# A change to a kernel

A Trainium2 kernel in raw Bass. Each change is traced through the code before it is run; then its result is given, and at the end why.

## The inputs

From the reference program:

~~~python
kernel_name = 'mk_xattn_ffn_d1_seqx_r2_07dc6f'
~~~

The reference program's inputs, by name, type and shape:

~~~text
x: float32 [4, 2048, 512]
ctx_1024: float32 [4, 154, 512]
mask_SxS2_ik0: int32 [2048, 154]
L0_xattn_Wq: float32 [16, 512, 32]
L0_xattn_Wk: float32 [16, 512, 32]
L0_xattn_Wv: float32 [16, 512, 32]
L0_xattn_Wo: float32 [512, 512]
L0_ffn_W1: float32 [512, 2048]
L0_ffn_b1: float32 [2048]
L0_ffn_A1: float32 [3, 512, 8]
L0_ffn_B1: float32 [3, 8, 2048]
L0_ffn_R1: float32 [512, 3]
L0_ffn_W2: float32 [2048, 512]
L0_ffn_b2: float32 [512]
L0_ffn_A2: float32 [3, 2048, 8]
L0_ffn_B2: float32 [3, 8, 512]
L0_ffn_R2: float32 [2048, 3]
~~~

## The kernel

This version passes the check below. Parts that the changes do not touch are left out, as marked.

~~~python
from contextlib import ExitStack
import concourse.bass as bass
from concourse import mybir
F32 = mybir.dt.float32
F32R = mybir.dt.float32r
I32 = mybir.dt.int32
ALU = mybir.AluOpType
ACT = mybir.ActivationFunctionType
AX = mybir.AxisListType
P = 128
B, S, D = 4, 2048, 512
KEYS, H = 154, 16
DK = D // H
# ... lines 14 to 16 left out
C = D // P
G = C
HG = P // DK
HALF = P // 2
LEFT = KEYS - P
TILE = 512
SUB = TILE // P
TILES = B * S // TILE
TILES_B = S // TILE
UNITS = G * SUB
PAIR = 2 * KEYS
ER = E * R
FC = F // P
MASKED = -3.0e38
Q = 32
# ... lines 32 to 35 left out
HI, LO = 0, 1
PARTS = ((HI, HI), (HI, LO), (LO, HI))
def raw(ap):
    return ap.bitcast(F32)
def held(engine, value):
    return value if isinstance(value, int) else engine.to_reg(value)
class Banks:
    def __init__(self, nc, stack):
        self.bank = [stack.enter_context(nc.psum_tensor(f"bank{i}", [P, 512], F32)) for i in range(8)]
    def __getitem__(self, i):
        return self.bank[i]
def prepare(nc, sem, banks, ident, sum_parts, wq, wo, ar, b2s, ctx, Wq, Wk, Wv, Wo, lora, k_parts, v_parts, b1_parts):
    A1, B1, R1, b1, A2, B2, R2, b2 = lora
    with ExitStack() as stack:
        def sb(name, shape, dt):
            return stack.enter_context(nc.sbuf_tensor(name, shape, dt))
# ... lines 52 to 84 left out
        def result(u):
            bank = banks[u % 8]
# ... lines 87 to 103 left out
        with nc.Block() as block:
            @block.sync
            def _(sp):
                sp.dma_start(ctx_main[:, :, :], ctx[:, 0:P, :].rearrange("b k d -> k b d")).then_inc(ctx_loaded, 16)
                for b in range(B):
                    sp.dma_start(ctx_left[b * LEFT:(b + 1) * LEFT, :], ctx[b, P:KEYS, :]).then_inc(ctx_loaded, 16)
# ... lines 110 to 114 left out
                for c0, n, A, Rt in ((0, C, A1, R1), (C, FC, A2, R2)):
                    for e in range(E):
                        sp.dma_start(ar_raw[:, c0:c0 + n, e * R:(e + 1) * R],
                                     A[e, :, :].rearrange("(c p) r -> p c r", p=P)).then_inc(lora_loaded, 16)
# ... lines 119 to 129 left out
                for i in (HI, LO):
                    for b in range(B):
                        sp.dma_start(k_parts[i, b, :, :, :], raw(k_out[:, i, :, b, :])).then_inc(parts_stored, 16)
                sp.wait_ge(bank_lo, USES)
                for i in (HI, LO):
                    sp.dma_start(v_parts[i, :, 0:P, :].rearrange("b k d -> k b d"),
                                 raw(v_out[:, :, i, :])).then_inc(parts_stored, 16)
                    for b in range(B):
                        sp.dma_start(v_parts[i, b, P:KEYS, :],
                                     raw(vl_out[b * LEFT:(b + 1) * LEFT, i, :])).then_inc(parts_stored, 16)
                sp.wait_ge(lora_lo, 2)
                sp.dma_start(b1_parts, raw(b1s[:, :])).then_inc(parts_stored, 16)
                sp.wait_ge(parts_stored, 16 * (2 * B + 2 + 2 * B + 1))
            @block.tensor
            def _(pe):
# ... lines 145 to 169 left out
                for g in range(G):
                    for b in range(0, B, 2):
                        u = K0 + 2 * g + b // 2
                        free(u)
                        for n, (c, (i, j)) in enumerate((c, ij) for c in range(C) for ij in PARTS):
# ... lines 175 to 179 left out
                for b in range(B + 1):
# ... lines 181 to 183 left out
                    for n, (c, (i, j)) in enumerate((c, ij) for c in range(C) for ij in PARTS):
                        keys = ctxT[:, i, c, b, 0:P] if b < B else ctxT_left[:, i, c, :]
                        last = pe.matmul(banks[u % 8][0:rows, :], keys, wv[:, j, c, :],
# ... lines 187 to 189 left out
            def _(act):
# ... lines 191 to 194 left out
                for u in range(USES):
                    for n in WEIGHT_BEFORE.get(u, ()):
                        src, dst, loaded = weights[n]
                        act.wait_ge(loaded, 16 * C)
                        nc.scalar.activation(dst[:, HI, :, :], src[:, :, :], ACT.Copy).then_inc(weight_hi, 1)
                    psum, parts = result(u)
                    act.wait_ge(bank_full, u + 1)
                    nc.scalar.activation(parts[HI], psum, ACT.Copy).then_inc(bank_hi, 1)
# ... lines 203 to 208 left out
            def _(dve):
                for u in range(USES):
                    for n in WEIGHT_BEFORE.get(u, ()):
                        src, dst, loaded = weights[n]
                        dve.wait_ge(weight_hi, n + 1)
                        nc.vector.tensor_tensor(dst[:, LO, :, :], src[:, :, :], raw(dst[:, HI, :, :]),
# ... lines 215 to 217 left out
                    nc.vector.tensor_tensor(parts[LO], psum, raw(parts[HI]), ALU.subtract).then_inc(bank_lo, 1)
                dve.wait_ge(lora_hi, 3)
                nc.vector.tensor_tensor(ar[:, :, Q:Q + AR], ar_raw[:, :, :], raw(ar[:, :, 0:AR]),
                                        ALU.subtract).then_inc(lora_lo, 1)
                for t, cols in ((b1s, slice(0, F)), (b2s, slice(F, F + D))):
                    nc.vector.tensor_tensor(t[Q:2 * Q, :], b_raw[Q:2 * Q, cols], raw(t[Q:2 * Q, :]),
                                            ALU.subtract).then_inc(lora_lo, 1)
            @block.gpsimd
            def _(pool):
# ... lines 227 to 232 left out
                nc.gpsimd.memset(b_raw[:, :], 0.0).then_inc(lora_zero, 1)
                nc.gpsimd.memset(raw(ar[:, :, :]), 0.0).then_inc(lora_zero, 1)
                nc.gpsimd.affine_select(out=sum_parts[:, :], in_=sum_parts[:, :], compare_op=ALU.not_equal,
                                        fill=1.0, base=0, pattern=[[-1, AR]], channel_multiplier=1).then_inc(ident_zero, 1)
                pool.wait_ge(ident_zero, 3)
                nc.gpsimd.affine_select(out=sum_parts[:, :], in_=sum_parts[:, :], compare_op=ALU.not_equal,
                                        fill=1.0, base=-Q, pattern=[[-1, AR]], channel_multiplier=1).then_inc(ident_zero, 1)
                pool.wait_ge(bank_lo, C + 1)
                for i in (HI, LO):
                    for c in range(C):
                        last = nc.gpsimd.tensor_copy(
# ... lines 244 to 269 stand in the diff
    "steady": STEADY,
    "last": {n: [x for x in l if x[1] <= 0] for n, l in STEADY.items()},
    "after": AFTER,
}
def two_bank_plan():
# ... lines 275 to 284 stand in the diff
    return turns
def attention(nc, sem, banks, ident, wq, wo, x, mask, k_parts, v_parts, x1):
    with ExitStack() as stack:
        def sb(name, shape, dt):
            return stack.enter_context(nc.sbuf_tensor(name, shape, dt))
        keys = sb("keys", [P, 2, G, 2, PAIR], F32R)
        vals = sb("vals", [P, 2, G, HG, P], F32R)
        vals_left = sb("vals_left", [HG * LEFT, 2, G, P], F32R)
        xn = sb("xn", [P, SUB, D], F32)
        xres = sb("xres", [P, SUB, D], F32)
# ... lines 295 to 302 stand in the diff
        normed = sb("normed", [P, 4, HG * KEYS], F32)
        pT = sb("pT", [P, 2, 2, HG, TILE], F32R)
        pT_left = sb("pT_left", [HG * LEFT, 2, 2, TILE], F32R)
        oT = sb("oT", [P, 2, G, TILE], F32R)
        top = sb("top", [P, 2, HG], F32)
        neg_top = sb("neg_top", [P, 2, HG], F32)
        total = sb("total", [P, 2, HG], F32)
        inv_total = sb("inv_total", [P, 2, HG], F32)
        stats = sb("stats", [P, SUB, 6], F32)
        moments = sb("moments", [P, SUB, 2], F32)
        var_eps = sb("var_eps", [P, SUB], F32)
        minus_half = sb("minus_half", [P, SUB], F32)
        rstd = sb("rstd", [P, SUB], F32)
        score_bank = (banks[0], banks[1])
        p_bank = (banks[2], banks[3])
        left_bank = banks[4]
        pv_bank = banks[5]
        two_banks = (banks[6], banks[7])
# ... lines 321 to 329 stand in the diff
        x_normed = sem("x_normed")
        scores_full = sem("scores_full")
        scores_read = sem("scores_read")
        neg_done = sem("neg_done")
        exp_done = sem("exp_done")
        inv_done = sem("inv_done")
        probs_normed = sem("probs_normed")
        p_full, p_hi, p_lo = sem("p_full"), sem("p_hi"), sem("p_lo")
        left_hi, left_lo = sem("left_hi"), sem("left_lo")
        full = {k: sem(f"{k}_full") for k in ("A", "Q", "Y", "PV")}
        hi = {k: sem(f"{k}_hi") for k in ("A", "Q", "PV")}
        lo = {k: sem(f"{k}_lo") for k in ("A", "Q", "PV")}
        y_added = sem("y_added")
        def count(t, i):
            return t * 4 + (i + 1)
        def units(t, n):
            return t * UNITS + (n + 1)
        turns = two_bank_plan()
        x_rows = x.rearrange("b (t s p) d -> (b t) p s d", s=SUB, p=P)
        x1_rows = x1.rearrange("(t s p) d -> t p s d", s=SUB, p=P)
        mask_rows = mask.rearrange("(t s p) k -> t p s k", s=SUB, p=P)
        def walk(kind, t, step, engine_is_pe=False):
            plan = PLANS[kind]
            steps = range({"before": 1, "after": LAG + 1}.get(kind, STEPS))
            for n in steps:
                found = plan.get(n, ()) if kind == "before" or engine_is_pe else plan.get(n - 1, ())
                if kind == "before" or (kind == "after" and n == LAG):
                    late = None
                elif kind == "after":
                    late = (t, UNITS - LAG + n)
                elif n >= LAG:
# ... lines 361 to 367 stand in the diff
            with engine.Fori(1, TILES - 1) as t:
                tile("steady", t)
            tile("last", TILES - 1)
            tile("after", TILES - 1)
# ... lines 372 to 384 stand in the diff
                            cols = slice(h * DK, (h + 1) * DK)
                            v = v_parts[i, b, :, :].rearrange("k (g c) -> k g c", g=G)
                            sp.dma_start(raw(vals[:, i, :, h, cols]), v[0:P, :, cols]).then_inc(vals_loaded, 16)
# ... lines 388 to 404 stand in the diff
                        sp.wait_ge(bias_done, value)
                        sp.dma_start(mask_in[:, :, :], mask_rows[(tb + 2) % TILES_B]).then_inc(mask_loaded, 16)
                    if new_batch is not None:
                        value = held(sp, count(t, G - 1))
                        sp.wait_ge(ready, 3)
                        sp.wait_ge(full["PV"], value)
                        load_vals(new_batch)
                    for s in range(SUB):
                        value = held(sp, count(t, s))
                        sp.wait_ge(ready, 3)
                        sp.wait_ge(y_added, value)
                        sp.dma_start(x1_rows[t, :, s, :], xres[:, s, :]).then_inc(x1_stored, 16)
                    value = held(sp, (t + 1) * 16 * SUB)
                    sp.wait_ge(ready, 3)
                    sp.wait_ge(x1_stored, value)
# ... lines 420 to 426 stand in the diff
                sp.wait_ge(bias_done, 1)
                sp.dma_start(mask_in[:, :, :], mask_rows[1]).then_inc(mask_loaded, 16)
                with sp.Fori(0, B - 1) as b:
                    for tb in range(TILES_B):
                        traffic(b * TILES_B + tb, tb, new_batch=b + 1 if tb == TILES_B - 1 else None)
                for tb in range(TILES_B):
                    traffic((B - 1) * TILES_B + tb, tb, ahead=tb < TILES_B - 2)
            @block.tensor
            def _(pe):
                def score(t, n):
# ... lines 437 to 444 stand in the diff
                        for j in (HI, LO):
                            last = pe.matmul(score_bank[p][:, 0:PAIR], qT[:, g % 2, p, s * P:(s + 1) * P],
                                             keys[:, j, g, p, :], start=(j == HI), stop=(j == LO))
                    last.then_inc(scores_full, 1)
                def transpose_probs(t, n):
                    g, s = n // SUB, n % SUB
                    early = isinstance(t, int) and t == 0
                    pe.wait_ge(probs_normed, units(t, n))
                    if not (early and n < 2):
                        pe.wait_ge(p_lo, units(t, n - 2))
                    if s == 0 and not (early and g == 0):
                        pe.wait_ge(left_lo, count(t, g - 1))
                    for h in range(HG):
                        pe.transpose(p_bank[n % 2][:, h * P:(h + 1) * P],
# ... lines 459 to 504 stand in the diff
                            score(t, n)
                        if late is not None:
                            transpose_probs(*late)
                        for s in stages:
                            stage(kind, *s)
                    walk(kind, t, step, engine_is_pe=True)
                all_tiles(pe, tile)
            @block.scalar
            def _(act):
                def split(psum, part, wait, value, done):
                    act.wait_ge(wait, value)
                    nc.scalar.activation(part, psum, ACT.Copy).then_inc(done, 1)
                def exps(t, n):
                    act.wait_ge(neg_done, units(t, n))
                    if not (isinstance(t, int) and t == 0 and n < 2):
                        act.wait_ge(probs_normed, units(t, n - 2))
                    for h in range(HG):
                        last = nc.scalar.activation(probs[:, n % 2, h, :], scores[:, n % 2, h, :], ACT.Exp,
                                                    bias=neg_top[:, n % 2, h:h + 1],
                                                    accum_out=total[:, n % 2, h:h + 1])
                    last.then_inc(exp_done, 1)
                def probs_hi(t, n):
                    g, s = n // SUB, n % SUB
                    if s == 0 and not (isinstance(t, int) and t == 0 and g < 2):
                        act.wait_ge(full["PV"], count(t, g - 2))
                    split(p_bank[n % 2][:, :].rearrange("p (h k) -> p h k", h=HG),
                          pT[:, g % 2, HI, :, s * P:(s + 1) * P], p_full, units(t, n), p_hi)
                    if s == SUB - 1:
# ... lines 533 to 539 stand in the diff
                                split(two_banks[turns[kind, rel][0]][:, :], xnT[:, HI, i, :],
                                      full[what], count(tt, i), hi[what])
                            elif what == "Q":
                                bank = two_banks[turns[kind, rel][0]]
                                act.wait_ge(full[what], count(tt, i))
                                nc.scalar.activation(qT[0:HALF, i % 2, 0, :], bank[0:HALF, :], ACT.Copy)
                                nc.scalar.activation(qT[HALF:P, i % 2, 1, :], bank[HALF:P, :],
                                                     ACT.Copy).then_inc(hi[what], 1)
                        if late is not None:
                            probs_hi(*late)
                        if kind in ("first", "steady", "last"):
                            exps(t, n)
                    walk(kind, t, step)
                all_tiles(act, tile)
            @block.vector
            def _(dve):
                zeros = nc.vector.memset(raw(keys[:, :, :, :, :]), 0.0)
                zeros.then_inc(ready, 1)
                nc.vector.memset(minus_half[:, :], -0.5).then_inc(ready, 1)
# ... lines 559 to 597 stand in the diff
                def probs_lo(t, n):
                    g, s = n // SUB, n % SUB
                    split(p_bank[n % 2][:, :].rearrange("p (h k) -> p h k", h=HG),
                          [pT[:, g % 2, i, :, s * P:(s + 1) * P] for i in (HI, LO)], p_hi, units(t, n), p_lo)
                    if s == SUB - 1:
                        split(left_bank[0:HG * LEFT, :], [pT_left[:, g % 2, i, :] for i in (HI, LO)],
                              left_hi, count(t, g), left_lo)
                def row_stats(t, s):
                    if s == 0:
                        dve.wait_ge(x_loaded, (t + 1) * 16)
                    nc.vector.bn_stats(stats[:, s, :], xn[:, s, :]).then_inc(stats_step, 1)
                    first_step = held(dve, t * (2 * SUB) + (2 * s + 1))
                    dve.wait_ge(ready, 3)
                    dve.wait_ge(stats_step, first_step)
                    nc.vector.bn_aggr(moments[:, s, :], stats[:, s, :]).then_inc(stats_step, 1)
                    if s == SUB - 1:
                        dve.wait_ge(stats_step, (t + 1) * (2 * SUB))
                        nc.vector.tensor_scalar(var_eps[:, :], moments[:, :, 1], EPS, None,
                                                ALU.add).then_inc(var_done, 1)
# ... lines 617 to 629 stand in the diff
                                dve.wait_ge(full[what], count(tt, i))
                                nc.vector.tensor_tensor(xres[:, i, :], two_banks[turns[kind, rel][0]][:, :],
                                                        xres[:, i, :], ALU.add).then_inc(y_added, 1)
                            elif what == "PV":
                                split(pv_bank[:, :], [oT[:, j, i, :] for j in (HI, LO)],
                                      hi[what], count(tt, i), lo[what])
                            elif what == "A":
                                split(two_banks[turns[kind, rel][0]][:, :], [xnT[:, j, i, :] for j in (HI, LO)],
                                      hi[what], count(tt, i), lo[what])
                            else:
                                bank = two_banks[turns[kind, rel][0]]
                                dve.wait_ge(hi[what], count(tt, i))
                                nc.vector.tensor_tensor(qT[HALF:P, i % 2, 0, :], bank[0:HALF, :],
                                                        raw(qT[0:HALF, i % 2, 0, :]), ALU.subtract)
                                nc.vector.tensor_tensor(qT[0:HALF, i % 2, 1, :], bank[HALF:P, :],
                                                        raw(qT[HALF:P, i % 2, 1, :]), ALU.subtract).then_inc(lo[what], 1)
                        if kind in ("first", "steady", "last") and n > 0:
                            invert(t, n - 1)
                        if late is not None:
# ... lines 649 to 654 stand in the diff
                all_tiles(dve, tile)
            @block.gpsimd
            def _(pool):
                nc.gpsimd.memset(raw(vals[:, :, :, :, :]), 0.0)
                nc.gpsimd.memset(raw(vals_left[:, :, :, :]), 0.0).then_inc(ready, 1)
                def layer_norm(t, s):
                    if s == 0:
                        pool.wait_ge(var_done, t + 1)
                        nc.gpsimd.tensor_tensor(rstd[:, :], var_eps[:, :], minus_half[:, :],
                                                ALU.pow).then_inc(rstd_done, 1)
                        tile_rstd = held(pool, t + 1)
                        pool.wait_ge(ready, 3)
                        pool.wait_ge(rstd_done, tile_rstd)
                    last = nc.gpsimd.tensor_scalar(xn[:, s, :], xn[:, s, :], moments[:, s, 0:1],
                                                   rstd[:, s:s + 1], ALU.subtract, ALU.mult)
                    if s == SUB - 1:
                        last.then_inc(x_normed, 1)
                def normalise(t, n):
                    pool.wait_ge(inv_done, units(t, n))
                    if not (isinstance(t, int) and t == 0 and n < 4):
                        pool.wait_ge(p_full, units(t, n - 4))
                    inv = inv_total[:, n % 2, :].unsqueeze(2)
                    for a, b, c in ((0, P, 0), (P, KEYS, HG * P)):
                        last = nc.gpsimd.tensor_tensor(
                            normed[:, n % 4, c:c + HG * (b - a)].rearrange("p (h k) -> p h k", h=HG),
                            probs[:, n % 2, :, a:b], inv.to_broadcast([P, HG, b - a]), ALU.mult)
                    last.then_inc(probs_normed, 1)
                def tile(kind, t):
                    if kind == "before":
                        for s in range(SUB):
                            layer_norm(0, s)
                    if kind not in ("first", "steady", "last"):
                        return
                    for n in range(UNITS):
# ... lines 689 to 692 left out
def ffn(nc, sem, banks, ident, sum_parts, ar, b2s, W1, W2, b1_parts, x1, out):
    with ExitStack() as stack:
        def sb(name, shape, dt):
            return stack.enter_context(nc.sbuf_tensor(name, shape, dt))
# ... lines 697 to 701 left out
        xnT = sb("ffn_xnT", [P, 2, 2, C, TILE], F32R)
        hid = sb("hid", [P, 2, 2, TILE], F32R)
        z_rows = sb("z_rows", [2 * Q, TILE], F32)
# ... lines 705 to 711 left out
        zs = sb("zs", [P, SUB, 3, Q], F32R)
# ... lines 713 to 721 left out
        ready = sem("ffn_ready")
# ... lines 723 to 736 left out
        y_full, y_added = sem("y_full"), sem("ffn_y_added")
# ... lines 738 to 743 left out
        def nth(kind, layer, t):
            if layer == 0:
                return 1 if kind == "before" else t * 2
# ... lines 747 to 757 left out
            tile("first", 0, 0)
            with engine.Fori(0, (TILES - 2) // 2) as pair:
                tile("steady", pair * 2 + 1, 1)
                tile("steady", pair * 2 + 2, 0)
            tile("last", TILES - 1, 1)
        with nc.Block() as block:
            @block.sync
            def _(sp):
                def load_x(t, s):
                    if not (isinstance(t, int) and t == 0 and s < 2):
                        value = held(sp, subs(t, s - 2))
                        sp.wait_ge(ready, 3)
                        sp.wait_ge(x_full, value)
                    sp.dma_start(xin[:, s % 2, :], x1_rows[t, :, s, :]).then_inc(xin_loaded[s % 2], 16)
                def tile(kind, t, parity):
# ... lines 773 to 775 left out
                    if kind != "first":
                        for s in range(SUB):
                            value = held(sp, subs(t - 1, s))
                            sp.wait_ge(ready, 3)
                            sp.wait_ge(y_added, value)
                            sp.dma_start(out_rows[t - 1, :, s, :], xres[:, s, :]).then_inc(stored, 16)
                        value = held(sp, t * (16 * SUB))
                        sp.wait_ge(ready, 3)
                        sp.wait_ge(stored, value)
# ... lines 785 to 789 left out
                def before():
                    load_x(0, 0)
                    load_x(0, 1)
                    for j in range(FC):
# ... lines 794 to 805 left out
                        if j == 0:
                            sp.dma_start(raw(b1s[:, :]), b1_parts).then_inc(b1s_loaded, 16)
                    sp.wait_ge(w_lo, 2 * FC)
                all_tiles(sp, before, tile)
                for s in range(SUB):
                    sp.wait_ge(y_added, subs(TILES - 1, s))
# ... lines 812 to 814 left out
            def _(pe):
# ... lines 816 to 863 left out
                def f2(t, j):
# ... lines 865 to 868 left out
                    for s in range(SUB):
                        if j == 0 and not early:
                            pe.wait_ge(y_added, subs(t - 1, s))
# ... lines 872 to 884 left out
                def before():
# ... lines 886 to 920 left out
            def _(act):
                def split_w(j):
# ... lines 923 to 927 left out
                    nc.scalar.activation(w2[:, HI, j, :], xres[:, 2 + j % 2, :], ACT.Copy).then_inc(w_hi, 1)
# ... lines 929 to 932 left out
                def copy_z(layer, n):
                    act.wait_ge(z_full, n)
                    nc.scalar.activation(z_rows[:, :], z_bank[layer][0:2 * Q, :], ACT.Copy).then_inc(z_copied, 1)
# ... lines 936 to 941 left out
                def relu(t, j):
                    act.wait_ge(f1_full, blocks(t, j))
                    nc.scalar.activation(hid[:, j % 2, HI, :], f1_bank[j % 2][:, :], ACT.Relu).then_inc(h_hi, 1)
                def before():
# ... lines 946 to 980 left out
            def _(dve):
                nc.vector.memset(minus_half[:, :], -0.5).then_inc(ready, 1)
                nc.vector.memset(raw(zs[:, :, :, :]), 0.0).then_inc(ready, 1)
                dve.wait_ge(ready, 2)
                nc.vector.memset(raw(zs[:, :, 0:2, ER:ER + 1]), 1.0).then_inc(ready, 1)
                def split_w(j):
                    dve.wait_ge(w_hi, 2 * j + 1)
                    nc.vector.tensor_tensor(w1[:, LO, :, j * P:(j + 1) * P],
                                            xres[:, j % 2, :].rearrange("p (c f) -> p c f", c=C),
                                            raw(w1[:, HI, :, j * P:(j + 1) * P]), ALU.subtract).then_inc(w_lo, 1)
# ... lines 991 to 993 left out
                def row_stats(t, s):
# ... lines 995 to 998 left out
                    dve.wait_ge(ready, 3)
# ... lines 1000 to 1002 left out
                    nc.vector.tensor_scalar(var_eps[:, s % 2:s % 2 + 1], moments[:, s % 2, 1:2], EPS, None,
                                            ALU.add).then_inc(stats_step, 1)
# ... lines 1005 to 1015 left out
                def route(layer, n):
# ... lines 1017 to 1024 left out
                    nc.vector.tensor_reduce(g_top[:, :], logits, AX.X, ALU.max).then_inc(gate_step, 1)
# ... lines 1026 to 1029 left out
                    nc.vector.tensor_reduce(g_sum[:, :], g_exp[:, :, :], AX.X, ALU.add).then_inc(gate_step, 1)
# ... lines 1031 to 1033 left out
                    nc.vector.scalar_tensor_tensor(out=gate[:, :, :], in0=g_exp[:, :, :], scalar=1.0 / R,
                                                   in1=g_inv[:, :].unsqueeze(2).to_broadcast([P, SUB, E]),
                                                   op0=ALU.mult, op1=ALU.mult).then_inc(gate_step, 1)
                    after(6)
                    nc.vector.tensor_tensor(zg[:, :, :].rearrange("p s (e r) -> p s e r", e=E),
                                            z[:, :, 0:ER].rearrange("p s (e r) -> p s e r", e=E),
                                            gate[:, :, :].unsqueeze(3).to_broadcast([P, SUB, E, R]),
                                            ALU.mult).then_inc(gate_step, 1)
# ... lines 1042 to 1047 left out
                def before():
# ... lines 1049 to 1059 left out
                def tile(kind, t, parity):
# ... lines 1061 to 1079 left out
                    for s in range(SUB):
                        dve.wait_ge(y_full, subs(t, s))
                        nc.vector.tensor_tensor(xres[:, s, :], y_bank[s][:, :], xres[:, s, :],
                                                ALU.add).then_inc(y_added, 1)
                all_tiles(dve, before, tile)
            @block.gpsimd
            def _(pool):
                def layer_norm(t, s):
# ... lines 1088 to 1091 left out
                    pool.wait_ge(ready, 3)
                    pool.wait_ge(rstd_done, own_rstd)
                    nc.gpsimd.tensor_scalar(xin[:, s % 2, :], xin[:, s % 2, :], moments[:, s % 2, 0:1],
                                            rstd[:, s % 2:s % 2 + 1], ALU.subtract, ALU.mult).then_inc(x_normed, 1)
# ... lines 1096 to 1100 left out
def build(nc, x, ctx, mask, Wq, Wk, Wv, Wo, W1, b1, A1, B1, R1, W2, b2, A2, B2, R2, out):
    k_parts = nc.dram_tensor("k_parts", (2, B, P, G, KEYS), F32, kind="Internal").ap()
# ... lines 1103 to 1105 left out
    with ExitStack() as stack:
        def sem(name):
            return stack.enter_context(nc.semaphore(name))
# ... lines 1109 to 1113 left out
        with ExitStack() as first_two:
            wq = first_two.enter_context(nc.sbuf_tensor("wq", [P, 2, C, D], F32R))
            wo = first_two.enter_context(nc.sbuf_tensor("wo", [P, 2, C, D], F32R))
            prepare(nc, sem, banks, ident, sum_parts, wq, wo, ar, b2s, ctx, Wq, Wk, Wv, Wo,
                    (A1, B1, R1, b1, A2, B2, R2, b2), k_parts, v_parts, b1_parts)
            attention(nc, sem, banks, ident, wq, wo, x, mask, k_parts, v_parts, x1)
# ... lines 1120 to 1123 left out
def kernel(**inputs):
# ... lines 1125 to 1130 left out
    for name in _INS:
        a = _np.ascontiguousarray(inputs[name])
        arrays[f"in_{name}_dram"] = a
        args.append(nc.dram_tensor(f"in_{name}_dram", a.shape, _mybir.dt.from_np(a.dtype), kind="ExternalInput").ap())
    args.append(nc.dram_tensor("out_0_dram", (B, S, D), F32, kind="ExternalOutput").ap())
# ... lines 1136 to 1138 left out
~~~

## The check

Each version is built for the chip and then run in the instruction-level simulator with its race detector on. The run must end, and the outputs must be finite and agree with the reference within bounds. A version can fail by a data race, a semaphore race, a deadlock, NaN or inf, wrong values, a read of memory that it has not written, or a refusal by the build. The simulator fills memory that was never written with NaN and refuses most reads of bytes that still belong to an earlier tile.

## Change 1, to the kernel above

~~~diff
--- before.py
+++ after.py
@@ -244,26 +244,29 @@
                             ctxT[:, i, c, :, P:KEYS],
                             raw(ctxT_left[:, i, c, :]).rearrange("p (b k) -> p b k", b=B))
                 last.then_inc(left_copied, 1)
+ALL = 2
 STEADY = {
-    0: [("PV", -1, 2)],
-    1: [("Q", 0, 1)],
-    3: [("PV", -1, 3)],
-    4: [("Q", 0, 2)],
-    5: [("Y", -1, 0)],
-    6: [("Y", -1, 1)],
-    7: [("Y", -1, 2)],
-    8: [("Y", -1, 3)],
-    9: [("PV", 0, 0)],
-    10: [("Q", 0, 3)],
-    11: [("A", 1, 0), ("A", 1, 1)],
-    12: [("A", 1, 2), ("A", 1, 3)],
-    13: [("PV", 0, 1)],
-    14: [("Q", 1, 0)],
+    0: [("PV", -1, 2, 1)],
+    1: [("Q", 0, 1, ALL)],
+    2: [("Q", 0, 2, 0)],
+    3: [("PV", -1, 3, ALL)],
+    4: [("Q", 0, 2, 1)],
+    5: [("Y", -1, 0, ALL)],
+    6: [("Y", -1, 1, ALL)],
+    7: [("Y", -1, 2, ALL)],
+    8: [("Q", 0, 3, ALL)],
+    9: [("Y", -1, 3, ALL)],
+    10: [("PV", 0, 0, ALL)],
+    11: [("A", 1, 0, ALL), ("A", 1, 1, ALL)],
+    12: [("PV", 0, 1, 0), ("A", 1, 2, ALL), ("A", 1, 3, ALL)],
+    13: [("PV", 0, 1, 1)],
+    14: [("Q", 1, 0, ALL)],
+    15: [("PV", 0, 2, 0)],
 }
 LAG = 3
 STEPS = UNITS
-BEFORE = {0: [("A", 0, c) for c in range(C)] + [("Q", 0, 0)]}
-AFTER = {0: [("PV", 0, 2)], LAG - 1: [("PV", 0, 3)] + [("Y", 0, s) for s in range(SUB)]}
+BEFORE = {0: [("A", 0, c, ALL) for c in range(C)] + [("Q", 0, 0, ALL)]}
+AFTER = {0: [("PV", 0, 2, 1)], LAG - 1: [("PV", 0, 3, ALL)] + [("Y", 0, s, ALL) for s in range(SUB)]}
 PLANS = {
     "before": BEFORE,
     "first": {n: [x for x in l if x[1] >= 0] for n, l in STEADY.items()},
@@ -275,10 +278,10 @@
     turns, used = {}, []
     for kind in ("before", "first", "steady", "last", "after"):
         for n in sorted(PLANS[kind]):
-            for stage in PLANS[kind][n]:
-                if stage[0] != "PV":
-                    turns[kind, stage] = (len(used) % 2, used[-2] if len(used) > 1 else None)
-                    used.append(stage)
+            for what, dt, i, part in PLANS[kind][n]:
+                if what != "PV" and part != 1:
+                    turns[kind, (what, dt, i)] = (len(used) % 2, used[-2] if len(used) > 1 else None)
+                    used.append((what, dt, i))
         if kind in ("first", "steady"):
             used = [(a, dt - 1, i) for a, dt, i in used]
             assert len(used) % 2 == 1
@@ -295,8 +298,8 @@
         xnT = sb("xnT", [P, 2, C, TILE], F32R)
         qT = sb("qT", [P, 2, 2, TILE], F32R)
         mask_in = sb("mask_in", [P, SUB, KEYS], I32)
-        bias = sb("bias", [P, SUB, KEYS], F32)
-        nan_row = sb("nan_row", [P, SUB], F32)
+        bias = sb("bias", [P, SUB, KEYS + 1], F32)
+        next_bias = sb("next_bias", [P, SUB, KEYS + 1], F32)
         any_row = sb("any_row", [P, 3, SUB], F32)
         scores = sb("scores", [P, 2, HG, KEYS], F32)
         probs = sb("probs", [P, 2, HG, KEYS], F32)
@@ -321,9 +324,11 @@
         ready = sem("att_ready")
         x_loaded, mask_loaded = sem("x_loaded"), sem("mask_loaded")
         xres_loaded, x1_stored = sem("xres_loaded"), sem("x1_stored")
-        keys_loaded, vals_loaded = sem("keys_loaded"), sem("vals_loaded")
+        keys_loaded = [sem(f"keys_loaded{g}") for g in range(G)]
+        vals_loaded = sem("vals_loaded")
         bias_done = sem("bias_done")
         bias_step = sem("bias_step")
+        bias_moved = sem("bias_moved")
         stats_step = sem("stats_step")
         var_done = sem("var_done")
         rstd_done = sem("rstd_done")
@@ -361,7 +366,8 @@
                     late = (t, n - LAG)
                 else:
                     late = None if kind == "first" else (t - 1, UNITS - LAG + n)
-                step(n, late, [(a, t + dt, i, (a, dt, i)) for a, dt, i in found])
+                step(n, late, [(a, t + dt, i, part, (a, dt, i)) for a, dt, i, part in found
+                               if part != 0 or engine_is_pe])
         def all_tiles(engine, tile):
             tile("before", 0)
             tile("first", 0)
@@ -372,13 +378,14 @@
         with nc.Block() as block:
             @block.sync
             def _(sp):
-                def load_keys(b):
-                    for i in (HI, LO):
+                def load_keys(b, g):
+                    for r in range(HG):
                         for p in range(2):
-                            for r in range(HG):
-                                h = 2 * p + r % 2
-                                sp.dma_start(raw(keys[r * DK:(r + 1) * DK, i, :, p, (r % 2) * KEYS:(r % 2 + 1) * KEYS]),
-                                             k_parts[i, b, h * DK:(h + 1) * DK, :, :]).then_inc(keys_loaded, 16)
+                            h = 2 * p + r % 2
+                            sp.dma_start(
+                                raw(keys[r * DK:(r + 1) * DK, :, g, p, (r % 2) * KEYS:(r % 2 + 1) * KEYS]),
+                                k_parts[:, b, h * DK:(h + 1) * DK, g, :].rearrange("i k n -> k i n"),
+                            ).then_inc(keys_loaded[g], 16)
                 def load_vals(b):
                     for i in (HI, LO):
                         for h in range(HG):
@@ -388,17 +395,22 @@
                             sp.dma_start(raw(vals_left[h * LEFT:(h + 1) * LEFT, i, :, cols]),
                                          v[P:KEYS, :, cols]).then_inc(vals_loaded, 16)
                 def traffic(t, tb, ahead=True, new_batch=None):
+                    def next_keys(groups):
+                        for g in groups:
+                            value = held(sp, units(t, SUB * g + SUB - 1))
+                            sp.wait_ge(ready, 3)
+                            sp.wait_ge(scores_full, value)
+                            load_keys(new_batch, g)
                     sp.dma_start(xres[:, :, :], x_rows[t]).then_inc(xres_loaded, 16)
+                    if new_batch is not None:
+                        next_keys(range(G - 1))
                     if ahead:
                         value = held(sp, count(t + 1, C - 1))
                         sp.wait_ge(ready, 3)
                         sp.wait_ge(full["A"], value)
                         sp.dma_start(xn[:, :, :], x_rows[t + 2]).then_inc(x_loaded, 16)
                     if new_batch is not None:
-                        value = held(sp, units(t, UNITS - 1))
-                        sp.wait_ge(ready, 3)
-                        sp.wait_ge(scores_full, value)
-                        load_keys(new_batch)
+                        next_keys([G - 1])
                     if ahead:
                         value = held(sp, t + 2)
                         sp.wait_ge(ready, 3)
@@ -420,7 +432,8 @@
                 sp.dma_start(xn[:, :, :], x_rows[0]).then_inc(x_loaded, 16)
                 sp.dma_start(mask_in[:, :, :], mask_rows[0]).then_inc(mask_loaded, 16)
                 sp.wait_ge(ready, 3)
-                load_keys(0)
+                for g in range(G):
+                    load_keys(0, g)
                 load_vals(0)
                 sp.wait_ge(full["A"], count(0, C - 1))
                 sp.dma_start(xn[:, :, :], x_rows[1]).then_inc(x_loaded, 16)
@@ -437,8 +450,7 @@
                     g, s = n // SUB, n % SUB
                     if s == 0:
                         pe.wait_ge(lo["Q"], count(t, g))
-                    if n == 0:
-                        pe.wait_ge(keys_loaded, (t // TILES_B + 1) * (16 * 4 * HG))
+                        pe.wait_ge(keys_loaded[g], (t // TILES_B + 1) * (16 * 2 * HG))
                     if not (isinstance(t, int) and t == 0 and n == 0):
                         pe.wait_ge(scores_read, units(t, n - 1))
                     for p in range(2):
@@ -459,46 +471,51 @@
                                      normed[:, n % 4, h * P:(h + 1) * P], ident[:, :])
                     pe.transpose(left_bank[0:HG * LEFT, s * P:(s + 1) * P],
                                  normed[:, n % 4, HG * P:HG * KEYS], ident[:, :]).then_inc(p_full, 1)
-                def stage(kind, what, t, i, rel):
-                    if what == "PV":
-                        pe.wait_ge(p_lo, units(t, SUB * i + SUB - 1))
-                        pe.wait_ge(left_lo, count(t, i))
-                        if i == 0:
-                            pe.wait_ge(vals_loaded, (t // TILES_B + 1) * (16 * 4 * HG))
-                        if not (isinstance(t, int) and t == 0 and i == 0):
-                            pe.wait_ge(lo["PV"], count(t, i - 1))
-                        m = 0
-                        for h in range(HG + 1):
-                            for a, b in PARTS:
-                                v = vals[:, a, i, h, :] if h < HG else vals_left[:, a, i, :]
-                                p = pT[:, i % 2, b, h, :] if h < HG else pT_left[:, i % 2, b, :]
-                                last = pe.matmul(pv_bank[:, :], v, p, start=(m == 0), stop=(m == 3 * HG + 2))
-                                m += 1
-                        last.then_inc(full["PV"], 1)
-                        return
-                    turn, before = turns[kind, rel]
-                    bank = two_banks[turn]
-                    if before is not None:
-                        then = t - rel[1] + before[1]
-                        pe.wait_ge(y_added if before[0] == "Y" else lo[before[0]], count(then, before[2]))
+                def stage(kind, what, t, i, part, rel):
+                    if what != "PV":
+                        turn, before = turns[kind, rel]
+                        bank = two_banks[turn]
+                        if before is not None and part != 1:
+                            then = t - rel[1] + before[1]
+                            pe.wait_ge(y_added if before[0] == "Y" else lo[before[0]], count(then, before[2]))
                     if what == "A":
                         if i == 0:
                             pe.wait_ge(x_normed, t + 1)
                         for s in range(SUB):
                             last = pe.transpose(bank[:, s * P:(s + 1) * P], xn[:, s, i * P:(i + 1) * P], ident[:, :])
-                    elif what == "Q":
-                        if i == 0:
+                        last.then_inc(full["A"], 1)
+                        return
+                    if what == "PV":
+                        products = [(a, b, h) for h in range(HG + 1) for a, b in PARTS]
+                    else:
+                        products = [(a, b, c) for c in range(C) for a, b in PARTS]
+                    half = len(products) // 2
+                    start, stop = {0: (0, half), 1: (half, len(products)), ALL: (0, len(products))}[part]
+                    if start == 0:
+                        if what == "PV":
+                            pe.wait_ge(p_lo, units(t, SUB * i + SUB - 1))
+                            pe.wait_ge(left_lo, count(t, i))
+                            if i == 0:
+                                pe.wait_ge(vals_loaded, (t // TILES_B + 1) * (16 * 4 * HG))
+                            if not (isinstance(t, int) and t == 0 and i == 0):
+                                pe.wait_ge(lo["PV"], count(t, i - 1))
+                        elif what == "Q" and i == 0:
                             pe.wait_ge(lo["A"], count(t, C - 1))
-                        for m, (c, (a, b)) in enumerate((c, ab) for c in range(C) for ab in PARTS):
-                            last = pe.matmul(bank[:, :], wq[:, a, c, i * P:(i + 1) * P], xnT[:, b, c, :],
-                                             start=(m == 0), stop=(m == 3 * C - 1))
-                    else:
-                        if i == 0:
+                        elif what == "Y" and i == 0:
                             pe.wait_ge(lo["PV"], count(t, G - 1))
-                        for m, (c, (a, b)) in enumerate((c, ab) for c in range(C) for ab in PARTS):
-                            last = pe.matmul(bank[:, :], oT[:, a, c, i * P:(i + 1) * P], wo[:, b, c, :],
-                                             start=(m == 0), stop=(m == 3 * C - 1))
-                    last.then_inc(full[what], 1)
+                    for m in range(start, stop):
+                        a, b, c = products[m]
+                        if what == "PV":
+                            v = vals[:, a, i, c, :] if c < HG else vals_left[:, a, i, :]
+                            p = pT[:, i % 2, b, c, :] if c < HG else pT_left[:, i % 2, b, :]
+                            out, left, right = pv_bank, v, p
+                        elif what == "Q":
+                            out, left, right = bank, wq[:, a, c, i * P:(i + 1) * P], xnT[:, b, c, :]
+                        else:
+                            out, left, right = bank, oT[:, a, c, i * P:(i + 1) * P], wo[:, b, c, :]
+                        last = pe.matmul(out[:, :], left, right, start=(m == 0), stop=(m == len(products) - 1))
+                    if stop == len(products):
+                        last.then_inc(full[what], 1)
                 def tile(kind, t):
                     def step(n, late, stages):
                         if kind in ("first", "steady", "last"):
@@ -533,7 +550,7 @@
                         split(left_bank[0:HG * LEFT, :], pT_left[:, g % 2, HI, :], p_full, units(t, n), left_hi)
                 def tile(kind, t):
                     def step(n, late, stages):
-                        for what, tt, i, rel in stages:
+                        for what, tt, i, _, rel in stages:
                             if what == "PV":
                                 split(pv_bank[:, :], oT[:, HI, i, :], full[what], count(tt, i), hi[what])
                             elif what == "A":
@@ -559,39 +576,46 @@
                 def split(psum, parts, wait, value, done):
                     dve.wait_ge(wait, value)
                     nc.vector.tensor_tensor(parts[LO], psum, raw(parts[HI]), ALU.subtract).then_inc(done, 1)
+                NEXT_MASK = 6
                 def mask_bias(t):
                     dve.wait_ge(mask_loaded, (t + 1) * 16)
-                    nc.vector.tensor_scalar(bias[:, :, :], mask_in[:, :, :], 0, MASKED,
+                    nc.vector.tensor_scalar(next_bias[:, :, 0:KEYS], mask_in[:, :, :], 0, MASKED,
                                             ALU.is_equal, ALU.mult).then_inc(bias_done, 1)
                     dve.wait_ge(bias_done, t + 1)
-                    nc.vector.tensor_reduce(any_row[:, 0, :], bias[:, :, :], AX.X, ALU.max).then_inc(bias_step, 1)
+                    nc.vector.tensor_reduce(any_row[:, 0, :], next_bias[:, :, 0:KEYS], AX.X, ALU.max).then_inc(bias_step, 1)
                     dve.wait_ge(bias_step, t * 4 + 1)
                     nc.vector.tensor_scalar(any_row[:, 1, :], any_row[:, 0, :], 0.0, None,
                                             ALU.is_equal).then_inc(bias_step, 1)
                     dve.wait_ge(bias_step, t * 4 + 2)
                     nc.vector.reciprocal(any_row[:, 2, :], any_row[:, 1, :]).then_inc(bias_step, 1)
                     dve.wait_ge(bias_step, t * 4 + 3)
-                    nc.vector.tensor_scalar(nan_row[:, :], any_row[:, 2, :], 0.0, None,
+                    nc.vector.tensor_scalar(next_bias[:, :, KEYS], any_row[:, 2, :], 0.0, None,
                                             ALU.mult).then_inc(bias_step, 1)
+                def move_bias(t, s):
+                    if s == 0:
+                        dve.wait_ge(bias_step, t * 4 + 4)
+                    if not (isinstance(t, int) and t == 0):
+                        dve.wait_ge(neg_done, units(t - 1, UNITS - SUB + s))
+                    nc.vector.tensor_copy(bias[:, s, :], next_bias[:, s, :]).then_inc(bias_moved, 1)
                 def read_scores(t, n):
                     unit, old = held(dve, units(t, n)), held(dve, units(t, n - 2))
-                    tile_bias = held(dve, t * 4 + 4) if n == 0 else None
+                    bias_there = held(dve, count(t, n)) if n < SUB else None
                     dve.wait_ge(ready, 3)
                     dve.wait_ge(scores_full, unit)
                     if not (isinstance(t, int) and t == 0 and n < 2):
                         dve.wait_ge(exp_done, old)
-                    if n == 0:
-                        dve.wait_ge(bias_step, tile_bias)
+                    if n < SUB:
+                        dve.wait_ge(bias_moved, bias_there)
                     for h in range(HG):
                         cols = slice((h % 2) * KEYS, (h % 2 + 1) * KEYS)
                         last = nc.vector.tensor_tensor_reduce(
                             out=scores[:, n % 2, h, :], in0=score_bank[h // 2][:, cols],
-                            in1=bias[:, n % SUB, :], scale=DK ** -0.5, scalar=MASKED,
+                            in1=bias[:, n % SUB, 0:KEYS], scale=DK ** -0.5, scalar=MASKED,
                             op0=ALU.add, op1=ALU.max, accum_out=top[:, n % 2, h:h + 1])
                     last.then_inc(scores_read, 1)
                     dve.wait_ge(scores_read, units(t, n))
                     nc.vector.tensor_scalar(neg_top[:, n % 2, :], top[:, n % 2, :], -1.0,
-                                            nan_row[:, n % SUB:n % SUB + 1], ALU.mult, ALU.add).then_inc(neg_done, 1)
+                                            bias[:, n % SUB, KEYS:KEYS + 1], ALU.mult, ALU.add).then_inc(neg_done, 1)
                 def invert(t, n):
                     dve.wait_ge(exp_done, units(t, n))
                     nc.vector.reciprocal(inv_total[:, n % 2, :], total[:, n % 2, :]).then_inc(inv_done, 1)
@@ -617,13 +641,14 @@
                 def tile(kind, t):
                     def step(n, late, stages):
                         if kind in ("first", "steady", "last"):
-                            if n == 0:
-                                mask_bias(t)
                             read_scores(t, n)
                         elif kind == "before":
                             for s in range(SUB):
                                 row_stats(0, s)
-                        for what, tt, i, rel in stages:
+                            mask_bias(0)
+                            for s in range(SUB):
+                                move_bias(0, s)
+                        for what, tt, i, _, rel in stages:
                             if what == "Y":
                                 if i == 0:
                                     dve.wait_ge(xres_loaded, (tt + 1) * 16)
@@ -649,6 +674,13 @@
                             probs_lo(*late)
                         if kind in ("first", "steady") and 1 <= n < 1 + SUB:
                             row_stats(t + 1, n - 1)
+                        if kind in ("first", "steady"):
+                            if n == NEXT_MASK:
+                                mask_bias(t + 1)
+                            if n > UNITS - SUB:
+                                move_bias(t + 1, n - (UNITS - SUB + 1))
+                            if n == UNITS - 1:
+                                move_bias(t + 1, SUB - 1)
                         if kind in ("first", "steady", "last") and n == UNITS - 1:
                             invert(t, n)
                     walk(kind, t, step)
~~~

### Trace

**Step 1. Hunks in order.**
- Plans: each stage gains a part (0, 1, ALL=2). PV 1, PV 2 and Q 2 are cut in two, and Q 3, Y 3 and PV 0 change step.
- `two_bank_plan`: part 1 takes no new turn on banks 6 and 7.
- Buffers: `bias` is one column wider, `nan_row` goes, `next_bias` [P,4,155] comes.
- Semaphores: `keys_loaded` becomes four, `bias_moved` is new.
- `walk`: part 0 goes to PE only, and the tuple gains `part`.
- SP: `load_keys(b, g)` works per group, and `next_keys` waits per group.
- PE: `score` waits on `keys_loaded[g]`; `stage` runs a range of products.
- ACT, DVE: unpacking of five fields. DVE builds the mask one tile early, then copies it slice by slice.

**Step 2. Do all users agree on the tuples?** `walk` builds `(a, t + dt, i, part, (a, dt, i))`. PE calls `stage(kind, *s)` against `stage(kind, what, t, i, part, rel)`; ACT and DVE unpack `what, tt, i, _, rel`. Pool loops over units directly in the printed lines. `turns` is keyed on the triple, which `rel` still is. The plan filters read `x[1]`, still dt.

**Step 3. Is a stage lost at step 15?** ACT and DVE see `plan.get(n - 1)`, so plan entry 15 never reaches them. Its only entry is `("PV", 0, 2, 0)`, which `part != 0 or engine_is_pe` would drop anyway. Part 1 stands at step 0 of the next tile, or `AFTER[0]`, and is met by ACT and DVE at n=1. "first" filters out the dt=-1 half, "last" keeps the dt=0 half. Each PV 2 therefore has both halves once on PE and one split.

**Step 4. Turns.** "before" uses 5. "first" adds Q1, Q2, Q3, four A and Q0: 13, odd. "steady" adds 12: 25, odd, so the parity repeats from tile to tile. "last" adds 7 (32), and "after" starts with Y0 on bank 6, behind Q3 at index 30, also bank 6. In steady: Q2 waits lo Q0; Y0 waits lo Q1; Y1 (step 6) waits lo Q2, made by DVE at step 5; Q3 (step 8) waits Y1, added at step 7; Y3 (step 9) waits Y2, added at step 8; A0 and A1 (step 11) wait Q3 (DVE step 9) and Y3 (step 10). A2 at step 12 waits lo A0, made by DVE at step 12 after `read_scores(12)`, whose matmuls PE issued earlier in that step. No cycle arises.

**Step 5. Split accumulations.** PV has 15 products, halves 0..6 and 7..14; Q has 12, halves 0..5 and 6..11. `start=(m == 0)` and `stop=(m == len(products) - 1)` occur once each. Between Q2's halves (steps 2, 4) the only other stage is PV on bank 5; between PV halves PE writes banks 0-4, 6 and 7. The Trainium skill's PSUM page limits a clearing start to its own bank, so no partial sum is lost. `full` is raised only when `stop == len(products)`, so nobody reads a half sum.

**Step 6. PV waits.** PV 0 (step 10) needs unit 3, done at step 6. PV 1 part 0 (step 12) needs unit 7 (step 10) and lo PV 0 (step 11). PV 2 part 0 (step 15) needs unit 11 (step 14) and lo PV 1 (step 14). PV 3 (step 3) needs unit 15 (step 2) and lo PV 2 (step 1). In the reverse direction, `probs_hi` of unit 8 at step 11 needs full PV 0 (step 10); unit 12 at step 15 needs PV 1 (step 13); unit 0 at step 3 of the next tile needs `count(t, 2)`, raised at step 0. Every producer is earlier.

**Step 7. Does the moved Q 3 overwrite live qT?** ACT writes `qT[.., 1, ..]` after full Q 3, issued by PE at step 8 after scores 4..7. The Trainium skill's tensor engine page has matmuls complete in program order, so those reads are finished. Q 2 completes at step 4 after units 0..3. `oT` slice 0 is rewritten after full PV 0 (step 10), behind Y3 (step 9). `xnT` is rewritten after A0 (step 11), behind Q 3.

**Step 8. Keys.** Destination `keys[r*32:.., :, g, p, cols]` is [32,2,154]; the source rearranged `i k n -> k i n` is the same shape, with the same h. Eight DMAs per group give 128, and PE waits `16 * 2 * HG` = 128 per batch, inside `if s == 0`. The overwrite follows scores_full at `units(t, 4g+3)`, so reads of group g are over; other groups' bytes are disjoint. SP waits for unit 11, then full A (step 12), then unit 15: a reachable order.

**Step 9. Mask.** `mask_bias(0)` runs in "before" on `mask_rows[0]`, whose load precedes SP's ready wait. `mask_bias(1)` in tile 0 at step 6 needs 32: SP loads after full A(0) and bias_done 1, both from "before". `mask_bias(t+1)` in tile t needs the load from `traffic(t-1)`, after bias_done t+1 and full A(t), both in tile t-1; `traffic(t-1)` itself starts after Y3 at step 10 of tile t-1. Loads total 2+14=16, matching tiles 0..15.

**Step 10. Bias copy.** Tile t+1, slice s: step 13 gives s=0, 14 gives 1, 15 gives 2 and 3. Each waits `neg_done` for unit 12+s, already issued on DVE; that instruction is the last reader of the slice, the extra column included. All 155 columns are written: 154 by the compare, the last by the final multiply, and s=0 waits bias_step 4t+4. Readers n<4 wait `count(t, n)`; later n reuse a slice already waited for. `next_bias` is rewritten at step 6, after the wait at n=3 for all four copies. Nothing there is left unordered.

**Step 11. Space and operands.** Attention's printed buffers with wq and wo total about 194 KiB; the shared ones (`ar`, `b2s`, `ident`, `sum_parts`) are declared in left-out lines. Growth is 2480 bytes (`bias` +16, `nan_row` -16). With F=2048 a guess gives about 202 of 208 KiB. Four more semaphores are few against the 256 on the core, of which some are reserved. The copy is fp32 SBUF to SBUF, and the scalar pointer is [P,1] in SBUF: legal. Register allocation for three more held values on each of SP and DVE is not visible.

**Step 12. Weighing.** No fault emerged. The riskiest new access is the `bias` overwrite while the old tile is still being scored, closed by `dve.wait_ge(neg_done, units(t - 1, UNITS - SUB + s))`. What remains is the unseen space and register total. The forecast is a pass.

Verdict before the run: it passes the check (chance of passing: 88 in 100).

### Result

The version passed the check.

## Why change 1 passed

A near version failed with a data race:

~~~text
RaceCondition: Single-core race (core 0)
WRITE(bias) without proper synchronization with prior op READ(bias) which is DVE instruction #255, but this WRITE is only synchronized with DVE instructions through #254.
Prior Instruction I-3233 : DVE TensorScalarPtr wait:S[scores_read]>=16 out=[dt.float32@neg_top_set+4:[[8, 128], [1, 4]]] in=[dt.float32@top_set+4:[[8, 128], [1, 4]], -1, dt.float32@bias_set+619:[[620, 128], [1, 1]]] op0=AluOpType.mult reverse0=False op1=AluOpType.add reverse1=False apply_transpose=False is_tensor_scalar_addr=False is_scalar_tensor_tensor=False is_tensor_tensor_scan=False negate_second_output=False  update:S[neg_done]++1
[cut]
~~~

From that version to this one:

~~~diff
--- before.py
+++ after.py
@@ -595,4 +595,6 @@
                     if s == 0:
                         dve.wait_ge(bias_step, t * 4 + 4)
+                    if not (isinstance(t, int) and t == 0):
+                        dve.wait_ge(neg_done, units(t - 1, UNITS - SUB + s))
                     nc.vector.tensor_copy(bias[:, s, :], next_bias[:, s, :]).then_inc(bias_moved, 1)
                 def read_scores(t, n):
~~~

The easiest place to break was the copy into `bias` slice 3 for the next tile. In tile 0 at n = 15, `read_scores(t, 15)` ends with the `neg_top` instruction, which reads `bias[:, 3, KEYS:KEYS + 1]`. In the same step `move_bias(t + 1, SUB - 1)` overwrites that slice on the same engine.

The near version's message names this pair. The prior read is at `bias_set+619`, and 3 × 155 + 154 = 619. It waits `scores_read>=16`, so it is unit 15, and the write is synchronized only "through #254" while the read is "#255". The message supplies the rule: program order on DVE did not count as ordering the write behind the read.

Slices 0 to 2 were covered even without the added line. At steps 13, 14 and 15 `invert(t, n - 1)` waits `exp_done` of units 12, 13 and 14, and ACT's `exps` first waits `neg_done` of the same unit. For slice 3 the matching `invert(t, n)` comes after the copy.

The line `dve.wait_ge(neg_done, units(t - 1, UNITS - SUB + s))` closes it: for t = 1 and s = 3 it waits for 16, the increment made by that very read. Tile 0's copies skip it because `bias` has no earlier reader.

The trace in hindsight. The forecast was right. Step 10 decided it: it took the copies at steps 13 to 15, named the `neg_top` read as the slice's last, and closed it with the `neg_done` wait. It did not notice that only slice 3 depends on that wait, since `invert` already covers the other three.

The recounts agree: turns 5, 13, 25 and 32, 128 per key group, 16 mask loads, 2480 bytes of growth.

Step 11 rested on left-out buffers, a guessed F and unseen register allocation; the pass settles that this build fits. The run on a chip is not run.

To carry over. When a buffer is refilled early on the engine that still reads it, check for each slice that a wait reaches its last reader's increment, above all for the final slice, where waits meant for other work may come only after the refill.
